# A change to a kernel

A Trainium2 kernel in raw Bass. Each change is traced through the code before it is run; then its result is given, and at the end why.

## The inputs

From the reference program:

~~~python
kernel_name = 'mk_xattn_ffn_d1_seqx_r4_db7af0'
~~~

The reference program's inputs, by name, type and shape:

~~~text
x: float32 [8, 256, 256]
ctx_1024: float32 [8, 77, 256]
itok_BxS_0_1023: int32 [8, 256]
itok_BxS2_0_2047: int32 [8, 77]
L0_xattn_q1_w: float32 [256, 256]
L0_xattn_q2_w: float32 [256, 256]
L0_xattn_kv1_w: float32 [512, 256]
L0_xattn_kv2_w: float32 [512, 256]
L0_xattn_proj_w: float32 [256, 256]
L0_xattn_proj_b: float32 [256]
L0_xattn_norm_w: float32 [256]
L0_xattn_lambda_1: float32 [1, 16, 1, 1]
L0_xattn_lambda_2: float32 [1, 16, 1, 1]
L0_ffn_gate_w: float32 [8, 256]
L0_ffn_gate_up_proj: float32 [8, 2048, 256]
L0_ffn_down_proj: float32 [8, 256, 1024]
~~~

## The kernel

This version passes the check below. Parts that the changes do not touch are left out, as marked.

~~~python
from contextlib import ExitStack
import numpy as np
import concourse.bass as bass
from concourse import mybir
F32 = mybir.dt.float32
BF16 = mybir.dt.bfloat16
F16 = mybir.dt.float16
I32 = mybir.dt.int32
U32 = mybir.dt.uint32
ALU = mybir.AluOpType
ACT = mybir.ActivationFunctionType
AX = mybir.AxisListType
P = 128
B, S, D = 8, 256, 256
SK = 77
H, HD = 16, 16
E, FF = 8, 1024
T = B * S
TT = T // P
TPB = S // P
KC = D // P
FC = FF // P
CAP = 512
SUB = CAP // P
NS = (2 * T + E * (CAP - 1)) // CAP
NTP = NS * SUB
CANDS = (288, 304, 320, 352, 384, 448, CAP)
NM = (T - 1) // CANDS[0]
SCALE = HD ** -0.5
VW = HD + 1
W1N, W2N = KC * 2 * FF, FC * D
EW = 2 * (W1N + W2N)
CH = 1024
NCH = (W1N + W2N) // CH
EARLY = 4
STG = 2
ATT = [*range(EARLY * NCH), E * NCH - 2, E * NCH - 1]
LATE = [(n, half * CH // 2) for n in range(EARLY * NCH, E * NCH - 2) for half in range(2)]
LSTG = 4
UNITS = (2, 10, 1, 1, 2, 1)
NU = sum(UNITS)
FILL = [FC * s + c for s, chunks in enumerate(((1, 2, 5, 6), (3,), (1, 3, 5, 6, 7), (1, 3, 5, 6, 7), (1, 2, 3, 5, 6, 7), (1, 2, 3, 5, 6, 7))) for c in chunks]
FILL_HI = [k - 1 if k >= 2 * FC and k % FC == 1 else k for k in FILL]
JL = 4
RG = 4
def moe_attention_kernel(nc, x, ctxT, wqT, wkT, wvT, projT, proj_b, norm_w, lam1, lam2, gateT, w1, w2, out):
    ctx = ExitStack()
    with ctx:
        def sb(name, shape, dt):
            return ctx.enter_context(nc.sbuf_tensor(name, shape, dt))
        def sem(name):
            return ctx.enter_context(nc.semaphore(name))
        WE = sb("WE", [P, E, EW], BF16)
        FB = sb("FB", [P, 26624 // 2], BF16)
        identf = sb("identf", [P, P], F32)
        ident = identf[:, :].bitcast(BF16).rearrange("p (n two) -> p n two", two=2)[:, :, 1]
        slot_tok = sb("slot_tok", [P, NTP], I32)
        slot_w = sb("slot_w", [P, NTP], F32)
        slot_at = sb("slot_at", [1, 2 * NS], I32)
        def carver(flat, limit):
            at = [0]
            def take(n, dt=F32, parts=P):
                size = n * (2 if dt in (BF16, F16) else 4) // 2
                size += size % 2
                v = flat[0:parts, at[0]:at[0] + size]
                at[0] += size
                assert at[0] <= limit, (at[0], limit)
                return v if dt == BF16 else v.bitcast(dt)
            return take
# ... lines 70 to 76 left out
        VWP = H * VW + 16
# ... lines 78 to 112 left out
        after = carver(tail, 2 * W1N)
# ... lines 114 to 155 left out
        xg = [ffb(2 * D, BF16) for _ in range(2)]
        xgT = [ffb(4 * CAP, BF16).rearrange("p (c n) -> p c n", c=4) for _ in range(2)]
        hid = [ffb(CAP) for _ in range(2)]
        hT = [ffb(2 * CAP, BF16).rearrange("p (s n) -> p s n", s=2) for _ in range(3)]
        yT = ffb(KC * CAP).rearrange("p (k n) -> p k n", k=KC)
        y_sb = [ffb(D) for _ in range(2)]
        spare = carver(FB[:, 7680:13312], 5632)
        pr = [tail[:, 2 * W1N + 1024 * n:2 * W1N + 1024 * (n + 1)].bitcast(F32) for n in range(4)] + [spare(512) for _ in range(4)]
        late_stage = [tail[:, 2 * W1N + CH * n:2 * W1N + CH * (n + 1)].bitcast(F32) for n in range(LSTG)]
        stage = [FB[:, 3072 + 2 * CH * n:3072 + 2 * CH * (n + 1)].bitcast(F32) for n in range(STG)]
        logits = FB[:, 7168:7168 + 2 * TT * E].bitcast(F32).rearrange("p (t e) -> p t e", t=TT)
        banks = ctx.enter_context(nc.psum_tensor("bank", [P, 8, 512], F32))
        bank = [banks[:, i, :] for i in range(8)]
        sc_bank, st_bank, v_bank, ot_bank = bank[0:2], bank[2:4], bank[4:6], bank[4]
        A5, A6, A7 = bank[5], bank[6], bank[7]
        up_bank, turn_bank = [bank[0:2], bank[2:4]], bank[7]
        first_bank = bank[6], bank[7], bank[5], bank[0]
        def y_bank(s, kc):
            return bank[4 + (KC * s + kc) % 3]
        QROWS = 3 * HD + 2
        qd = [nc.dram_tensor(f"q_parts{p}", [2, QROWS, H, S], BF16, kind="Internal").ap() for p in range(2)]
        kd = nc.dram_tensor("k_parts", [2, 3 * HD, H, B * SK], BF16, kind="Internal").ap()
        xs = nc.dram_tensor("x_parts", [T + SUB * P, 2 * D], BF16, kind="Internal").ap()
        wd = nc.dram_tensor("w_parts", [P, 2 * W2N], BF16, kind="Internal").ap()
        const_ready = sem("const_ready")
        ctx_in = sem("ctx_in")
        kvw_in = sem("kvw_in")
# ... lines 183 to 256 left out
        xg_turned = [sem(f"xg_turned{p}") for p in range(2)]
        g_mm = sem("g_mm")
# ... lines 259 to 265 left out
        y_ready = sem("y_ready")
# ... lines 267 to 273 left out
        split_out = sem("split_out")
        parked_in = sem("parked_in")
        late_in = [sem(f"late_in{p}") for p in range(LSTG)]
        late_hi = sem("late_hi")
        neg_ready = sem("neg_ready")
        diff_mm = sem("diff_mm")
        diff_ready = sem("diff_ready")
        late_lo = sem("late_lo")
        y_out = [sem(f"y_out{p}") for p in range(2)]
        xg_in = [sem(f"xg_in{p}") for p in range(2)]
        xg_first = [sem(f"xg_first{p}") for p in range(2)]
        block = ctx.enter_context(nc.Block())
        PE_PLAN = (
            ("DT", 0, -1), ("S", 2, 0), ("SC", 2, 1), ("S", 3, 0), ("X2", 0, -2), ("SC", 3, 1), ("S", 4, 0), ("S", 5, 0), ("PV", 0, 0),
            ("OT", 0, -1), ("S", 6, 0), ("S", 7, 0), ("SC", 4, 1), ("SC", 5, 1), ("DT", 1, -1), ("PJ", 0, -1), ("SC", 6, 1), ("S", 8, 0),
            ("S", 9, 0), ("SC", 7, 1), ("PV", 1, 0), ("XT", 0, 3), ("LG", 0, -2), ("SC", 8, 1), ("SC", 9, 1), ("X2", 1, -2), ("S", 10, 0),
            ("S", 11, 0), ("SC", 10, 1), ("Q", 0, 3), ("SC", 11, 1), ("OT", 1, -1), ("S", 12, 0), ("PV", 2, 0), ("S", 13, 0), ("PJ", 1, -1),
            ("MT", 0, 1), ("S", 14, 0), ("S", 15, 0), ("LG", 1, -2), ("Q", 1, 3), ("PV", 3, 0), ("SC", 0, 2), ("S", 0, 1), ("S", 1, 1), ("SC", 1, 2))
        ACT_PLAN = (
# ... lines 293 to 296 left out
        DVE_PLAN = (
# ... lines 298 to 301 left out
        POOL_PLAN = (
            ("L", 9, -1), ("L", 10, -1), ("L", 11, -1), ("L", 0, 0), ("RM", 1, -2), ("L", 1, 0), ("L", 2, 0), ("R2", 0, -2), ("R2", 1, -2),
            ("L", 3, 0), ("RS", 0, 3), ("L", 4, 0), ("L", 5, 0), ("L", 6, 0), ("L", 7, 0), ("RS", 1, 3), ("RM", 0, -1), ("L", 8, 0))
        SP_PLAN = (
            ("QI", 1, 1), ("OX", 0, -3), ("OX", 1, -3), ("W", 2, 0), ("QOH", 0, 2), ("OO", 0, -2), ("XD", 0, -1), ("QOL", 0, 2), ("W", 0, 1),
            ("OO", 1, -2), ("QOH", 1, 2), ("QOL", 1, 2), ("XA", 0, 4), ("W", 1, 1), ("QI", 0, 2), ("SH", 0, 1))
        FIRST = {"XT": 3, "XC": 3, "Q": 2, "QH": 2, "QL": 2, "QOH": 2, "QOL": 2, "QI": 2, "LS": 3, "RS": 3, "LN": 3, "XA": 4, "SC": 1,
                 "MX": 1, "W": 0}
        SPLIT_FIRST = 2
        def steps(plan):
            for b in range(-4, B + 3):
                for kind, i, ahead in plan:
                    if FIRST.get(kind, 0) <= b + ahead < B:
                        yield kind, i, b + ahead
        def piece_of(b, w):
            n = SPLIT_FIRST + 3 * b + w
            return n if n < len(ATT) else None
        def score_group(g):
            u, t = g // 2, g % 2
            return t, range(3 * u, min(3 * u + 3, H))
        def piece(n):
            e, c = n // NCH, n % NCH
            if c < W1N // CH:
                return w1[e, :, c * CH:(c + 1) * CH], c * CH, W1N
            c -= W1N // CH
            return w2[e, :, c * CH:(c + 1) * CH], 2 * W1N + c * CH, W2N
        def parts(n):
            _, o, apart = piece(ATT[n])
            if n >= EARLY * NCH:
                return split[n % 2][:, 0, :], split[n % 2][:, 1, :]
            e = n // NCH
            return WE[:, e, o:o + CH], WE[:, e, o + apart:o + apart + CH]
        def late_parts(j):
            n, at = LATE[j]
            _, o, apart = piece(n)
            return [WE[:, n // NCH, x + at:x + at + CH // 2] for x in (o, o + apart)]
        def gathered(c):
            return y_sb[c % 2].bitcast(BF16) if 2 <= c < 4 else xg[c % 2]
        @block.sync
        def _(sp):
            def load_x(b):
                if 2 * b > 0:
                    sp.wait_ge(xn_ready, 2 * b)
                sp.dma_start(xa, x[b * S:(b + 1) * S, :].rearrange("(t p) n -> p t n", p=P)).then_inc(xa_in, 16)
            load_x(0)
            for k in range(KC):
                sp.dma_start(wk_sb[:, k, :], wkT[k * P:(k + 1) * P, :]).then_inc(kvw_in, 16)
                sp.dma_start(ctx_sb[:, k, :], ctxT[k * P:(k + 1) * P, :]).then_inc(ctx_in, 16)
# ... lines 350 to 361 left out
            def load_piece(n):
                if n >= STG:
                    sp.wait_ge(w_lo, 4 * (n - STG + 1))
                sp.dma_start(stage[n % STG], piece(ATT[n])[0]).then_inc(stage_in[n % STG], 16)
            def park_piece(n):
                sp.wait_ge(w_lo, 4 * (n + 1))
                for i in range(2):
                    o = i * W2N + (n - EARLY * NCH) * CH
                    sp.dma_start(wd[:, o:o + CH], split[n % 2][:, i, :]).then_inc(split_out, 16)
            def load_late(j):
                n, at = LATE[j]
                if j < LSTG:
                    sp.wait_ge(pv_mm, H * B)
                elif j < LSTG + NU:
                    sp.wait_ge(diff_mm, j - LSTG + 1)
                else:
                    sp.wait_ge(late_lo, j - LSTG - NU + 1)
                if j == NU:
                    sp.wait_ge(xgt_mm, SUB)
                sp.dma_start(late_stage[j % LSTG], piece(n)[0][:, at:at + CH // 2]).then_inc(late_in[j % LSTG], 16)
            def stack_out(dst, r, parts, a, done):
                rows = dst[a, r * HD:(r + 1) * HD].rearrange("d (j half) n -> j d (half n)", half=2)
                src = parts[:, 2 * a:2 * a + 2, :].rearrange("p m n -> p (m n)")
                sp.dma_start(rows, src).then_inc(done, 16)
            def queries_out(b, a):
                if b >= 2:
                    for half in range(2):
                        sp.wait_ge(qst_in[b % 2][half], 32 * (b // 2))
                sp.wait_ge(qh_ready, 2 * b + a + 1)
                stack_out(qd[b % 2], 0, qh, a, qd_out)
                stack_out(qd[b % 2], 1, qh, a, qd_out)
            def queries_lo_out(b, a):
                sp.wait_ge(ql_ready, 2 * b + a + 1)
                stack_out(qd[b % 2], 2, ql, a, qd_out)
            def queries_in(b, half):
                heads = slice(half * H // 2, (half + 1) * H // 2)
                if b >= 2:
                    sp.wait_ge(st_mm, H * (b - 2) + (half + 1) * H // 2)
                for a in range(2):
                    if b == 0:
                        sp.dma_start(kst[0][64 * a:64 * a + 2 * HD, heads, a * SK:(a + 1) * SK],
                                     kd[a, 0:2 * HD, heads, 0:SK]).then_inc(kst_in[0][half], 16)
                        sp.dma_start(kst[0][64 * a + 2 * HD:64 * a + 3 * HD, heads, a * SK:(a + 1) * SK],
                                     kd[a, 0:HD, heads, 0:SK]).then_inc(kst_in[0][half], 16)
                    else:
                        sp.dma_start(kst[b % 2][64 * a:64 * a + 3 * HD, heads, a * SK:(a + 1) * SK],
                                     kd[a, :, heads, b * SK:(b + 1) * SK]).then_inc(kst_in[b % 2][half], 16)
                sp.wait_ge(qd_out, 96 * (b + 1))
                for a in range(2):
                    sp.dma_start(qst[b % 2][64 * a:64 * a + QROWS, heads, :], qd[b % 2][a, :, heads, :]).then_inc(qst_in[b % 2][half], 16)
            def shifts(b):
                sp.wait_ge(mT_ready, b + 1)
                for a in range(2):
                    sp.dma_start(qst[b % 2][64 * a + 48:64 * a + 50, :, :], mT[2 * H * a:2 * H * (a + 1), :]).then_inc(m_in, 16)
# ... lines 416 to 481 left out
            def turn_tile(s, i):
                c = SUB * s + i
                sp.wait_ge(xg_in[c % 2], 16 * (c // 2))
                if s >= 2:
                    sp.wait_ge(g_mm, FC * (s - 1))
                sp.dma_start(xgT[s % 2][:, :, i * P:(i + 1) * P], xg[c % 2].rearrange("p (k f) -> p k f", k=4), transpose=True).then_inc(xg_turned[c % 2], 16)
            def park_in():
                sp.wait_ge(split_out, 64)
                sp.wait_ge(late_lo, len(LATE) - NU)
                sp.dma_start(WE[:, E - 1, 2 * W1N:EW], wd).then_inc(parked_in, 16)
            due = [FILL[j - NU - LSTG] if j >= NU + LSTG else 0 for j in range(len(LATE))]
# ... lines 493 to 504 left out
        def _(pool):
            pool_count = [0]
            def step(ins, n=pool_count):
                ins.then_inc(pool_step, 1)
                n[0] += 1
                pool.wait_ge(pool_step, n[0])
            step(nc.gpsimd.memset(identf[:, :], 0.0))
            nc.gpsimd.affine_select(out=identf[:, :], in_=identf[:, :], compare_op=ALU.not_equal, fill=1.0, base=0,
                                    pattern=[[-1, P]], channel_multiplier=1).then_inc(const_ready, 1)
            step(nc.gpsimd.memset(negh, -0.5))
            def lo_part(n, quarter):
                hi, lo = parts(n)
                c = slice(quarter * CH // 4, (quarter + 1) * CH // 4)
                pool.wait_ge(w_hi, n + 1)
                nc.gpsimd.tensor_tensor(lo[:, c], stage[n % STG][:, c], hi[:, c], ALU.subtract).then_inc(w_lo, 1)
            def routing_constants():
                pool.wait_ge(v_ready, B)
                pool.wait_ge(kd_out, 16 * 6)
                step(nc.gpsimd.memset(r_ones, 1.0))
                nc.gpsimd.iota(r_rank, [[0, TT], [-1, E]], base=E, channel_multiplier=0, allow_small_or_imprecise_dtypes=True).then_inc(rconst_ready, 1)
                nc.gpsimd.iota(r_iota, [[1, P]], base=0, channel_multiplier=0, allow_small_or_imprecise_dtypes=True).then_inc(rconst_ready, 1)
                nc.gpsimd.iota(r_tok, [[P, TT]], base=1, channel_multiplier=1, allow_small_or_imprecise_dtypes=True).then_inc(rconst_ready, 1)
                nc.gpsimd.iota(r_pad.rearrange("p (s i) -> p s i", i=SUB), [[0, NS], [P, SUB]], base=T + 1, channel_multiplier=1, allow_small_or_imprecise_dtypes=True).then_inc(rconst_ready, 1)
                nc.gpsimd.affine_select(out=r_before, in_=r_ones, compare_op=ALU.is_gt, fill=0.0, base=0,
                                        pattern=[[1, P]], channel_multiplier=-1).then_inc(rconst_ready, 1)
# ... lines 530 to 534 left out
            def add_epsilon(w, t, src, src_sem, k, mul, eps, done):
                pool.wait_ge(src_sem, k + 1)
                nc.gpsimd.tensor_scalar(veps[:, w, t:t + 1], src, mul, eps, ALU.mult, ALU.add).then_inc(done, 1)
            def inverse_root(w, t, src_sem, k, done):
                pool.wait_ge(src_sem, k + 1)
                nc.gpsimd.tensor_tensor(rstd[:, w, t:t + 1], veps[:, w, t:t + 1], negh[:, 0:1], ALU.pow).then_inc(done, 1)
            def ln1(b):
                for t in range(TPB):
                    add_epsilon(0, t, mv[:, 0, t, 1:2], ln1_stats, TPB * b + t, 1.0, 1e-5, ln1_var)
                    inverse_root(0, t, ln1_var, TPB * b + t, ln1_rstd)
            ln1(0)
            pool.wait_ge(xn_ready, TPB)
            nc.gpsimd.memset(qst[1].rearrange("p h q -> p (h q)").bitcast(F32), 0.0).then_inc(stack1_ready, 1)
            step(nc.gpsimd.memset(kst[1].rearrange("p h n -> p (h n)").bitcast(F32), 0.0))
            nc.gpsimd.memset(kst[1][32:64, :, 0:SK], 1.0).then_inc(stack1_ready, 1)
            nc.gpsimd.memset(kst[1][96:128, :, SK:2 * SK], 1.0).then_inc(stack1_ready, 1)
            pool.wait_ge(stack1_ready, 3)
            ln1(1)
            ln1(2)
# ... lines 554 to 569 left out
            for i in range(TPB):
                pool.wait_ge(xm_out[i], 16 * B)
                pool.wait_ge(x2_out[i], 16 * B)
            pool.wait_ge(idx_ready, 1)
            def gather(c):
                if c in (4, 5):
                    pool.wait_ge(xgt_mm, c - 3)
                if c >= 6:
                    pool.wait_ge(xg_turned[c % 2], 16 * (c // 2 - 2))
                pool.indirect_dma_start(out=gathered(c), out_offset=None, in_=xs,
                                        in_offset=bass.IndirectOffsetOnAxis(ap=slot_tok[:, c:c + 1].bitcast(U32), axis=0),
                                        ).then_inc((xg_first if 2 <= c < 4 else xg_in)[c % 2], 16)
            def scatter(c):
                pool.wait_ge(y_ready, c + 1)
                if c >= SUB and c % SUB == 0:
                    for p in range(2):
                        pool.wait_ge(y_out[p], 8 * c)
                pool.indirect_dma_start(out=out, out_offset=bass.IndirectOffsetOnAxis(ap=slot_tok[:, c:c + 1].bitcast(U32), axis=0),
                                        in_=y_sb[c % 2], in_offset=None, compute_op=ALU.add).then_inc(y_out[c % 2], 16)
            for c in range(SUB + 2):
                gather(c)
            for s in range(NS):
                if s + 1 < NS:
                    gather(SUB * (s + 1) + 2)
                    gather(SUB * (s + 1) + 3)
                if s > 0:
                    scatter(SUB * (s - 1))
                    scatter(SUB * (s - 1) + 1)
                if s + 2 < NS:
                    gather(SUB * (s + 2))
                    gather(SUB * (s + 2) + 1)
                if s > 0:
                    scatter(SUB * (s - 1) + 2)
                    scatter(SUB * (s - 1) + 3)
            for i in range(SUB):
                scatter(SUB * (NS - 1) + i)
            for p in range(2):
                pool.wait_ge(y_out[p], 8 * NTP)
        @block.scalar
        def _(act):
            def hi_part(n):
                act.wait_ge(stage_in[n % STG], 16 * (n // STG + 1))
                if n == EARLY * NCH:
                    act.wait_ge(v_ready, B)
                    act.wait_ge(kd_out, 16 * 6)
                nc.scalar.activation(parts(n)[0], stage[n % STG], ACT.Copy).then_inc(w_hi, 1)
            def xnT_copy(b):
                act.wait_ge(xt_mm, b + 1)
                if 2 * b > 0:
                    act.wait_ge(q_mm, 2 * b)
                nc.scalar.activation(xnT.rearrange("p k n -> p (k n)"), A6[:, :], ACT.Copy).then_inc(xnT_ready, 1)
            def q_hi(b, a):
                act.wait_ge(q_mm, 2 * b + a + 1)
                if 96 * b > 0:
                    act.wait_ge(qd_out, 96 * b)
                nc.scalar.activation(qh[:, 2 * a:2 * a + 2, :].rearrange("p m n -> p (m n)"), (A6, A7)[a][:, :], ACT.Copy).then_inc(qh_ready, 1)
            def mt_copy(b):
                act.wait_ge(mt_mm, b + 1)
                if 32 * b > 0:
                    act.wait_ge(m_in, 32 * b)
                nc.scalar.activation(mT[0:64, :], A6[0:64, 0:S // 2].bitcast(BF16), ACT.Copy).then_inc(mT_ready, 1)
            def exp(b, h):
                n = b * H + h
                act.wait_ge(st_mm, n + 1)
                if n >= 8:
                    act.wait_ge(pv_mm, 4 * (n // 4 - 1))
                nc.scalar.activation(pr[n % 8][0:SK, :], st_bank[h % 2][0:SK, :], ACT.Exp).then_inc(p_ready, 1)
            def ots_copy(b, g):
                act.wait_ge(pv_mm, H * b + 4 * g + 4)
                if TPB * b > 0:
                    act.wait_ge(dt_mm, TPB * b)
                nc.scalar.activation(ots[:, g, :], ot_bank[:, :], ACT.Copy).then_inc(ots_ready, 1)
            def square(n, i):
                act.wait_ge(o_ready, n + 1)
                if n > 0:
                    act.wait_ge(ss_ready, n)
                nc.scalar.activation(sq_junk, o_sb[:, i, :], ACT.Square, accum_out=sumsq[:, i:i + 1]).then_inc(ss_ready, 1)
            def oT_copy(n):
                act.wait_ge(otr_mm, n + 1)
                if n > 0:
                    act.wait_ge(pj_mm, n)
                nc.scalar.activation(oT, A5[:, 0:KC * P], ACT.Copy).then_inc(oT_ready, 1)
            def x2_hi(b, i):
                act.wait_ge(x2_ready, TPB * b + i + 1)
                if b > 0:
                    act.wait_ge(x2_out[i], 16 * b)
                nc.scalar.activation(x2s[:, i, 0, :], x2[:, i, :], ACT.Copy).then_inc(x2h_ready, 1)
            def x2T_copy(n):
                act.wait_ge(x2t_mm, n + 1)
                if n > 0:
                    act.wait_ge(lg_mm, n)
                nc.scalar.activation(x2T, A7[:, 0:KC * P], ACT.Copy).then_inc(x2T_ready, 1)
            xnT_copy(0)
            for m in range(4):
                act.wait_ge(kv_mm, m + 1)
                for n in range(2):
                    w = B * SK // 2
                    nc.scalar.activation(kh[:, m, n * w:(n + 1) * w], bank[2 * m + n][:, 0:w], ACT.Copy, scale=SCALE).then_inc(kh_ready, 1)
            for a in range(2):
                q_hi(0, a)
# ... lines 670 to 675 left out
            def late_hi_part(j):
                act.wait_ge(late_in[j % LSTG], 16 * (j // LSTG + 1))
                nc.scalar.activation(late_parts(j)[0], late_stage[j % LSTG], ACT.Copy).then_inc(late_hi, 1)
            def difference(j):
                act.wait_ge(diff_mm, j + 1)
                nc.scalar.activation(late_parts(j)[1], bank[(3, 4)[j % 2]][:, :], ACT.Copy).then_inc(diff_ready, 1)
            act.wait_ge(kd_out, 16 * 6)
            for kind, i, b in steps(ACT_PLAN):
# ... lines 684 to 704 left out
            def xgT_copy(i):
                act.wait_ge(xgt_mm, i + 1)
                nc.scalar.activation(xgT[0][:, :, i * P:(i + 1) * P], first_bank[i][:, 0:2 * P].bitcast(BF16).rearrange("p (c n) -> p c n", c=4),
                                     ACT.Copy).then_inc(xgT_by_act, 1)
# ... lines 709 to 720 left out
            nc.scalar.activation(sq_junk[:, 0:1], sq_junk[:, 1:2], ACT.Silu)
            def silu(k):
                act.wait_ge(g_mm, k + 1)
                if k >= 2:
                    act.wait_ge(lo_ready, k - 1)
                nc.scalar.activation(hid[k % 2], up_bank[k % 2][0][:, :], ACT.Silu).then_inc(sil_ready, 1)
            def hidden_hi(k):
                act.wait_ge(h_ready, k + 1)
                if k >= 3:
                    act.wait_ge(d_mm, k - 2)
                nc.scalar.activation(hT[k % 3][:, 0, :], hid[k % 2], ACT.Copy).then_inc(hi_ready, 1)
            def yT_copy(s, kc):
                act.wait_ge(d_mm, FC * (s + 1))
                if s > 0:
                    act.wait_ge(yt_mm, 2 * s)
                nc.scalar.activation(yT[:, kc, :], y_bank(s, kc)[:, :], ACT.Copy).then_inc(yT_ready[kc], 1)
            act.wait_ge(idx_ready, 1)
            for s in range(NS):
                for c in range(FC):
                    k = FC * s + c
                    if k > 0:
                        hidden_hi(k - 1)
                    silu(k)
                    if c in (1, 2) and s > 0:
                        yT_copy(s - 1, c - 1)
                    if k in FILL_HI:
                        late_hi_part(NU + FILL_HI.index(k))
            hidden_hi(FC * NS - 1)
            yT_copy(NS - 1, 0)
        @block.vector
        def _(dve):
            count = [0]
            def step(ins):
                count[0] += 1
                ins.then_inc(dve_step, 1)
                dve.wait_ge(dve_step, count[0])
            def ln1_stats_of(b):
                dve.wait_ge(xa_in, 16 * (b + 1))
                for t in range(TPB):
                    if b > 0:
                        dve.wait_ge(xn_ready, TPB * b)
                    step(nc.vector.bn_stats(bn[:, 0, t, :], xa[:, t, :]))
                    nc.vector.bn_aggr(mv[:, 0, t, :], bn[:, 0, t, :]).then_inc(ln1_stats, 1)
            def ln1_norm(b):
                for t in range(TPB):
                    dve.wait_ge(ln1_rstd, TPB * b + t + 1)
                    if b > 0:
                        dve.wait_ge(xt_mm, b)
                    nc.vector.tensor_scalar(xn[:, t, :], xa[:, t, :], mv[:, 0, t, 0:1], rstd[:, 0, t:t + 1],
                                            ALU.subtract, ALU.mult).then_inc(xn_ready, 1)
            for n in range(3):
                nc.vector.memset(bank[n][:, (462, 462, 308)[n]:512], 0.0).then_inc(bank_ready, 1)
            ln1_stats_of(0)
            ln1_norm(0)
# ... lines 775 to 789 left out
            def q_lo(b, a):
                dve.wait_ge(qh_ready, 2 * b + a + 1)
                m = slice(2 * a, 2 * a + 2)
                nc.vector.tensor_tensor(ql[:, m, :].rearrange("p m n -> p (m n)"), (A6, A7)[a][:, :], qh[:, m, :].rearrange("p m n -> p (m n)"),
                                        ALU.subtract).then_inc(ql_ready, 1)
            def maxima(b, g):
                t, heads = score_group(g)
                k = len(heads)
                dve.wait_ge(sc_mm, 12 * b + g + 1)
                nc.vector.tensor_reduce(mx[:, t, :, heads[0]:heads[0] + k].rearrange("p a h -> p h a"),
                                        sc_bank[g % 2][:, 0:2 * SK * k].rearrange("p (h a k) -> p h a k", a=2, k=SK), AX.X, ALU.max).then_inc(mx_ready, 1)
            def negate(b):
                dve.wait_ge(mx_ready, 12 * (b + 1))
                if b > 0:
                    dve.wait_ge(mt_mm, b)
                src = mx.rearrange("p t a h -> p (t a) h")
                hi, lo = (mneg.rearrange("p t a s h -> p (t a) s h")[:, :, k, :] for k in range(2))
                step(nc.vector.tensor_scalar(hi, src, -1.0, None, ALU.mult))
                nc.vector.scalar_tensor_tensor(out=lo, in0=src, scalar=-1.0, in1=hi,
                                               op0=ALU.mult, op1=ALU.subtract).then_inc(mneg_ready, 1)
# ... lines 810 to 820 left out
            for k in range(KC):
                nc.vector.tensor_scalar(pj_sb[:, k, :], pj_sb[:, k, :], normw[:, k:k + 1], None, ALU.mult).then_inc(pj_ready, 1)
            step(nc.vector.tensor_tensor(lams[:, 2, :], lams[:, 1, :], lams[:, 0, :], ALU.subtract))
            step(nc.vector.tensor_scalar(lams[:, 2, :], lams[:, 2, :], -0.1, None, ALU.add))
# ... lines 825 to 889 left out
            def bc(v, n):
                return v.unsqueeze(2).broadcast_to([P, v.shape[1], n])
# ... lines 892 to 894 left out
            for c, m in ((0, r_m1), (1, r_m2)):
# ... lines 896 to 902 left out
                if c == 0:
                    step(nc.vector.scalar_tensor_tensor(out=r_two, in0=r_oh[0], scalar=-3.0e38, in1=logits, op0=ALU.mult, op1=ALU.add))
                    prev = r_two
            nc.vector.tensor_tensor(r_mask.rearrange("p e t -> p t e"), r_oh[0], r_oh[1], ALU.add).then_inc(route_m, 1)
            dve.wait_ge(route_a, 1)
            step(nc.vector.tensor_scalar(r_w[:, 0:TT], r_exp, 1.0, None, ALU.add))
# ... lines 909 to 918 left out
            J = len(CANDS)
# ... lines 920 to 949 left out
            step(nc.vector.tensor_copy(r_pos, halves(r_posi)))
            dve.wait_ge(w_lo, 4 * len(ATT))
            for q in range(RG):
                G = 2 * TT // JL // RG
                g = slice(q * G, (q + 1) * G)
                def spread(v, n):
                    return v[:, g, :].unsqueeze(2).broadcast_to([P, G, n, JL])
                step(nc.vector.tensor_tensor(here[:, g], r_cols[:, 0:NTP, :].unsqueeze(1).broadcast_to([P, G, NTP, JL]), spread(r_tile, NTP), ALU.is_equal))
                nc.vector.tensor_tensor(oneh[:, g], r_cols.unsqueeze(1).broadcast_to([P, G, P, JL]), spread(r_pos, P), ALU.is_equal).then_inc(route_t, 1)
                nc.vector.tensor_tensor(rtab[:, g, 0], here[:, g], spread(r_toks, NTP), ALU.mult).then_inc(route_t, 1)
            dve.wait_ge(route_mm, 2)
            toks = bank[2][:, 0:NTP]
            step(nc.vector.scalar_tensor_tensor(out=r_free, in0=toks, scalar=0.0, in1=r_pad, op0=ALU.is_equal, op1=ALU.mult))
            nc.vector.scalar_tensor_tensor(out=slot_tok[:, :], in0=toks, scalar=-1.0, in1=r_free, op0=ALU.add, op1=ALU.add).then_inc(idx_ready, 1)
            for q in range(RG):
                g = slice(q * G, (q + 1) * G)
                for k, v in ((1, halves(r_wh)), (2, halves(r_wl))):
                    nc.vector.tensor_tensor(rtab[:, g, k], here[:, g], spread(v, NTP), ALU.mult).then_inc(route_w, 1)
            every = lambda v: v.unsqueeze(1).broadcast_to([P, NS, E])
            slot_no = bc(r_iota[:, 0:NS], E)
# ... lines 970 to 980 left out
            step(nc.vector.tensor_reduce(r_lenf, r_left, AX.X, ALU.add))
            nc.vector.tensor_scalar(slot_at[:, NS:2 * NS], r_lenf[0:1, :], 1.0, float(CAP), ALU.max, ALU.min).then_inc(slots_ready, 1)
            dve.wait_ge(route_mm, 3)
            step(nc.vector.tensor_copy(r_tab.rearrange("p k n -> p (k n)"), bank[1][:, 0:2 * NTP]))
            nc.vector.tensor_tensor(slot_w[:, :], r_tab[:, 0, :], r_tab[:, 1, :], ALU.add).then_inc(w_ready, 1)
            for i in (1, 3):
                dve.wait_ge(xgt_mm, i + 1)
                nc.vector.tensor_copy(xgT[0][:, :, i * P:(i + 1) * P],
                                      first_bank[i][:, 0:2 * P].bitcast(BF16).rearrange("p (c n) -> p c n", c=4)).then_inc(xgT_by_dve, 1)
            def hidden(k):
                dve.wait_ge(sil_ready, k + 1)
                nc.vector.tensor_tensor(hid[k % 2], hid[k % 2], up_bank[k % 2][1][:, :], ALU.mult).then_inc(h_ready, 1)
            def hidden_lo(k):
                dve.wait_ge(hi_ready, k + 1)
                nc.vector.tensor_tensor(hT[k % 3][:, 1, :], hid[k % 2], hT[k % 3][:, 0, :], ALU.subtract).then_inc(lo_ready, 1)
            def yT_copy(s):
                dve.wait_ge(d_mm, FC * (s + 1))
                if s > 0:
                    dve.wait_ge(yt_mm, 2 * s)
                nc.vector.tensor_copy(yT[:, 1, :], y_bank(s, 1)[:, :]).then_inc(yT_ready[1], 1)
            def result(c):
                dve.wait_ge(yt_mm, c // 2 + 1)
                if c >= 2:
                    dve.wait_ge(y_out[c % 2], 16 * (c // 2))
                nc.vector.tensor_scalar(y_sb[c % 2], turn_bank[:, c % 2 * D:(c % 2 + 1) * D], slot_w[:, c:c + 1], None, ALU.mult).then_inc(y_ready, 1)
            def late_lo_part(j):
                dve.wait_ge(late_hi, j + 1)
                hi, lo = late_parts(j)
                nc.vector.tensor_tensor(lo, late_stage[j % LSTG], hi, ALU.subtract).then_inc(late_lo, 1)
            for s in range(NS):
                for c in range(FC):
                    k = FC * s + c
                    if k > 0:
                        hidden_lo(k - 1)
                    hidden(k)
                    if c in (4, 5, 7) and s > 0:
                        result(SUB * (s - 1) + (4, 5, 7).index(c))
                    if c == 0 and s > 1:
                        result(SUB * (s - 1) - 1)
                    if k in FILL:
                        late_lo_part(NU + FILL.index(k))
            hidden_lo(FC * NS - 1)
            yT_copy(NS - 1)
            for c in range(SUB * (NS - 1) - 1, NTP):
                result(c)
        @block.tensor
        def _(pe):
            taken = {5: None, 6: None, 7: None}
            def bank_for(n, sem_name, value):
                if taken[n]:
                    pe.wait_ge(*taken[n])
                taken[n] = (sem_name, value)
                return bank[n]
            pe.wait_ge(const_ready, 1)
            def transposed_x(b):
                pe.wait_ge(xn_ready, TPB * (b + 1))
                A = bank_for(6, xnT_ready, b + 1)
                for k in range(KC):
                    for t in range(TPB):
                        ins = nc.tensor.transpose(A[:, k * S + t * P:k * S + (t + 1) * P], xn[:, t, k * P:(k + 1) * P], identf[:, :])
                ins.then_inc(xt_mm, 1)
            def queries(b, a):
                pe.wait_ge(wq_in, 16 * KC)
                pe.wait_ge(xnT_ready, b + 1)
                A = bank_for(6 + a, ql_ready, 2 * b + a + 1)
                for half in range(2):
                    m = 2 * a + half
                    for k in range(KC):
                        ins = nc.tensor.matmul(A[:, half * S:(half + 1) * S], wq_sb[:, k, m * P:(m + 1) * P], xnT[:, k, :],
                                               start=(k == 0), stop=(k == KC - 1))
                ins.then_inc(q_mm, 1)
            def scores_for_max(b, g):
# ... lines 1053 to 1055 left out
                if g % 4 == 0 and g < 8:
                    pe.wait_ge(qst_in[b % 2][g // 4], 32 * (b // 2 + 1))
                    pe.wait_ge(kst_in[b % 2][g // 4], 32 * (b // 2 + 1) + (32 if b % 2 == 0 else 0))
                if 12 * b + g - 1 > 0:
                    pe.wait_ge(mx_ready, 12 * b + g - 1)
# ... lines 1061 to 1064 left out
            def transposed_max(b):
                pe.wait_ge(mneg_ready, b + 1)
                A = bank_for(6, mT_ready, b + 1)
                for t in range(TPB):
                    ins = nc.tensor.transpose(A[0:64, t * 64:(t + 1) * 64].bitcast(BF16), mneg[:, t].rearrange("p a s h -> p (a s h)"), ident[:, :])
                ins.then_inc(mt_mm, 1)
            def scores(b, h):
                n = H * b + h
                if h == 0:
                    pe.wait_ge(m_in, 32 * (b + 1))
                if n - 1 > 0:
                    pe.wait_ge(p_ready, n - 1)
                for a in range(2):
                    ins = nc.tensor.matmul(st_bank[h % 2][0:SK, a * S:(a + 1) * S], kst[b % 2][:, h, a * SK:(a + 1) * SK], qst[b % 2][:, h, :],
                                           start=True, stop=True)
                ins.then_inc(st_mm, 1)
            def weighted_values(b, g):
                n = 4 * b + g
                if n == 0:
                    pe.wait_ge(v_ready, B)
                    pe.wait_ge(vp_ready, 2)
                if n > 0:
                    pe.wait_ge(ots_ready, n)
                pe.wait_ge(p_ready, 4 * n + 4)
                for i in range(4):
                    h = 4 * g + i
                    nc.tensor.matmul(ot_bank[32 * i:32 * i + 32, :], vp[0:SK, b, h * VW:h * VW + 32], pr[(4 * n + i) % 8][0:SK, :],
                                     start=True, stop=True).then_inc(pv_mm, 1)
            def heads_to_tokens(n, i):
                pe.wait_ge(ots_ready, 4 * (n // TPB) + 4)
                for a in range(2):
                    A = bank_for(5 + a, o_ready, n + 1)
                    for g in range(4):
                        c = a * S + i * P
                        ins = nc.tensor.transpose(A[:, g * P:(g + 1) * P], ots[:, g, c:c + P], identf[:, :])
                ins.then_inc(dt_mm, 1)
            def turned(src, src_sem, n, done, bank_no, taken_by):
                pe.wait_ge(src_sem, n + 1)
                A = bank_for(bank_no, taken_by, n + 1)
                for k in range(KC):
                    ins = nc.tensor.transpose(A[:, k * P:(k + 1) * P], src[:, k * P:(k + 1) * P], identf[:, :])
                ins.then_inc(done, 1)
            def product(src, src_sem, n, weights, width, done, bank_no, taken_by):
                pe.wait_ge(src_sem, n + 1)
                A = bank_for(bank_no, taken_by, n + 1)
                for k in range(KC):
                    ins = nc.tensor.matmul(A[:, 0:width], src[:, k * P:(k + 1) * P], weights[:, k, :], start=(k == 0), stop=(k == KC - 1))
                ins.then_inc(done, 1)
# ... lines 1113 to 1145 left out
            def differences(n):
                for j in range(unit[0], unit[0] + n):
                    if j == 0:
                        pe.wait_ge(neg_ready, 1)
                        pe.wait_ge(ots_ready, 4 * B)
                    if j >= 2:
                        pe.wait_ge(diff_ready, j - 1)
                    pe.wait_ge(late_hi, j + 1)
                    to = bank[(3, 4)[j % 2]][:, :]
                    nc.tensor.matmul(to, identf[:, :], late_stage[j % LSTG], start=True, stop=False)
                    nc.tensor.matmul(to, nident, late_parts(j)[0], start=False, stop=True).then_inc(diff_mm, 1)
                unit[0] += n
# ... lines 1158 to 1184 left out
            nc.tensor.matmul(bank[0][:, 0:P], r_before, mask, start=True, stop=True)
            nc.tensor.matmul(bank[1][:, 0:P], r_ones, mask, start=True, stop=True).then_inc(route_mm, 1)
            differences(UNITS[1])
            for j in range(2 * TT):
# ... lines 1189 to 1205 left out
            def turned_rows(i):
                pe.wait_ge((xg_in if i < 2 else xg_first)[i % 2], 16)
                A = first_bank[i][:, 0:2 * P].bitcast(BF16)
                for c in range(4):
                    ins = nc.tensor.transpose(A[:, c * P:(c + 1) * P], gathered(i)[:, c * P:(c + 1) * P], ident[:, :])
                ins.then_inc(xgt_mm, 1)
            clamped = "the vector engine bounds the table by min and max before it stores it"
            def slot_table():
                _, v = nc.values_load_multi_w_load_instructions(slot_at[0:1, :], engines=[pe.engine], min_val=0, max_val=(E - 1) * EW,
                                                                skip_runtime_bounds_check_because=clamped)
                return v[0:NS], [nc.s_assert_within(n, 1, CAP, skip_runtime_bounds_check_because=clamped) for n in v[NS:2 * NS]]
            def set_length(s):
                pe.move_shape([long[s % 2]], [[(1, length[s])]])
            def up(s, c, at):
                k = FC * s + c
                if c == 0:
                    if s == 0:
                        pe.wait_ge(xgT_by_act, 2)
                        pe.wait_ge(xgT_by_dve, 2)
                    else:
                        for i in range(2):
                            pe.wait_ge(xg_turned[i], 32 * s)
                    if EARLY < s < E:
                        pe.wait_ge(late_lo, min((s - EARLY + 1) * 2 * NCH, len(LATE)) - NU)
                    if s == E - 1:
                        pe.wait_ge(parked_in, 16)
                if k == 1:
                    pe.wait_ge(diff_ready, NU)
                if k >= 2:
                    pe.wait_ge(h_ready, k - 1)
                terms = [(kc, wpart, part) for kc in range(KC) for wpart, part in ((0, 0), (0, 1), (1, 0))]
                for gu in range(2):
                    to = up_bank[k % 2][gu][:, :].shape_from_register(long[s % 2])
                    for z, (kc, wpart, part) in enumerate(terms):
                        o = wpart * W1N + kc * 2 * FF + gu * FF + c * P
                        ins = nc.tensor.matmul(to, wf[:, bass.ds(at + o, P)], xgT[s % 2][:, 2 * part + kc, :].shape_from_register(long[s % 2]),
                                               start=(z == 0), stop=(z == len(terms) - 1))
                ins.then_inc(g_mm, 1)
            def down(s, c, at):
                k = FC * s + c
                pe.wait_ge(lo_ready, k + 1)
                for kc in range(KC):
                    before = KC * s + kc - 3
                    if c == 0 and before >= 0:
                        pe.wait_ge(yT_ready[before % KC], before // KC + 1)
                    to = y_bank(s, kc)[:, :].shape_from_register(long[s % 2])
                    for wpart, part in ((0, 0), (0, 1), (1, 0)):
                        o = 2 * W1N + wpart * W2N + c * D + kc * P
                        first = c == 0 and wpart == 0 and part == 0
                        last = c == FC - 1 and wpart == 1
                        ins = nc.tensor.matmul(to, wf[:, bass.ds(at + o, P)], hT[k % 3][:, part, :].shape_from_register(long[s % 2]),
                                               start=first, stop=last, skip_group_check=True)
                ins.then_inc(d_mm, 1)
            def turned_result(s, half):
                for kc in range(KC):
                    pe.wait_ge(yT_ready[kc], s + 1)
                if 2 * s + half > 0:
                    pe.wait_ge(y_ready, 2 * (2 * s + half))
                for i in range(2):
                    r = (2 * half + i) * P
                    for kc in range(KC):
                        ins = nc.tensor.transpose(turn_bank[:, i * D + kc * P:i * D + (kc + 1) * P], yT[:, kc, r:r + P], identf[:, :])
                ins.then_inc(yt_mm, 1)
            differences(UNITS[4])
            turned_rows(0)
            turned_rows(1)
            differences(UNITS[5])
            turned_rows(2)
            pe.wait_ge(slots_ready, 1)
            at, length = slot_table()
            set_length(0)
            turned_rows(3)
            pe.wait_ge(w_ready, 1)
            pe.wait_ge(w_lo, 4 * EARLY * NCH)
            for s in range(NS):
                for c in range(FC):
                    up(s, c, at[s])
                    if c >= 2:
                        down(s, c - 2, at[s])
                    elif s > 0:
                        down(s - 1, FC - 2 + c, at[s - 1])
                    if c in (3, 6) and s > 0:
                        turned_result(s - 1, c // 6)
                    if c == 3 and s + 1 < NS:
                        set_length(s + 1)
            down(NS - 1, FC - 2, at[NS - 1])
            down(NS - 1, FC - 1, at[NS - 1])
            turned_result(NS - 1, 0)
            turned_result(NS - 1, 1)
_SHAPES = {"x": (T, D), "ctxT": (D, B * SK), "wqT": (D, 2 * D), "wkT": (D, 2 * D), "wvT": (D, D), "projT": (D, D),
           "proj_b": (D,), "norm_w": (D, 1), "lam1": (H,), "lam2": (H,), "gateT": (D, E), "w1": (E, P, W1N), "w2": (E, P, W2N)}
def kernel(**inputs):
    import concourse.bacc as _bacc
    from concourse.bass_utils import run_bass_kernel_spmd as _run
    a = {k: np.asarray(v) for k, v in inputs.items()}
    cont = np.ascontiguousarray
    kv1, kv2 = a["L0_xattn_kv1_w"], a["L0_xattn_kv2_w"]
    def by_half(w1, w2):
        return np.stack([w1, w2]).reshape(2, H // 2, 2, HD, D).transpose(4, 0, 2, 1, 3).reshape(D, 2 * D)
# ... lines 1305 to 1320 left out
    args = [nc.dram_tensor(n, shape, F32, kind="ExternalInput").ap() for n, shape in _SHAPES.items()]
    out = nc.dram_tensor("out", (T + SUB * P, D), F32, kind="ExternalOutput").ap()
# ... lines 1323 to 1326 left out
~~~

## The check

Each version is built for the chip and then run in the instruction-level simulator with its race detector on. The run must end, and the outputs must be finite and agree with the reference within bounds. A version can fail by a data race, a semaphore race, a deadlock, NaN or inf, wrong values, a read of memory that it has not written, or a refusal by the build. The simulator fills memory that was never written with NaN and refuses most reads of bytes that still belong to an earlier tile.

## Change 1, to the kernel above

~~~diff
--- before.py
+++ after.py
@@ -39,9 +39,12 @@
 LSTG = 4
 UNITS = (2, 10, 1, 1, 2, 1)
 NU = sum(UNITS)
-FILL = [FC * s + c for s, chunks in enumerate(((1, 2, 5, 6), (3,), (1, 3, 5, 6, 7), (1, 3, 5, 6, 7), (1, 2, 3, 5, 6, 7), (1, 2, 3, 5, 6, 7))) for c in chunks]
-FILL_HI = [k - 1 if k >= 2 * FC and k % FC == 1 else k for k in FILL]
+FILL_OF = ((1, 2, 5), (), (3, 4, 5, 7), (3, 4, 5, 7), (1, 2, 3, 4, 5, 6, 7), (1, 2, 3, 4, 5, 6, 7), (1, 2))
+FILL = [FC * s + c for s, chunks in enumerate(FILL_OF) for c in chunks]
+FILL_HI = [k - (k >= 2 * FC) * {1: 1, 2: 1, 3: len(FILL_OF[k // FC]) == 4}.get(k % FC, 0) for k in FILL]
 JL = 4
+LAST = NTP - SUB
+LAG = 3
 RG = 4
 def moe_attention_kernel(nc, x, ctxT, wqT, wkT, wvT, projT, proj_b, norm_w, lam1, lam2, gateT, w1, w2, out):
     ctx = ExitStack()
@@ -170,6 +173,8 @@
         A5, A6, A7 = bank[5], bank[6], bank[7]
         up_bank, turn_bank = [bank[0:2], bank[2:4]], bank[7]
         first_bank = bank[6], bank[7], bank[5], bank[0]
+        def turned_bank(n):
+            return {2 * NS - 3: y_bank(NS - 2, 1), 2 * NS - 1: bank[0]}.get(n, turn_bank)
         def y_bank(s, kc):
             return bank[4 + (KC * s + kc) % 3]
         QROWS = 3 * HD + 2
@@ -280,6 +285,7 @@
         diff_ready = sem("diff_ready")
         late_lo = sem("late_lo")
         y_out = [sem(f"y_out{p}") for p in range(2)]
+        y_end = sem("y_end")
         xg_in = [sem(f"xg_in{p}") for p in range(2)]
         xg_first = [sem(f"xg_first{p}") for p in range(2)]
         block = ctx.enter_context(nc.Block())
@@ -337,6 +343,10 @@
             return [WE[:, n // NCH, x + at:x + at + CH // 2] for x in (o, o + apart)]
         def gathered(c):
             return y_sb[c % 2].bitcast(BF16) if 2 <= c < 4 else xg[c % 2]
+        def result_tile(c):
+            if LAST - 2 <= c < LAST:
+                return xgT[NS % 2][:, c % 2, :].bitcast(F32)
+            return xg[c % 2].bitcast(F32) if LAST <= c < LAST + 2 else y_sb[c % 2]
         @block.sync
         def _(sp):
             def load_x(b):
@@ -583,9 +593,11 @@
                 pool.wait_ge(y_ready, c + 1)
                 if c >= SUB and c % SUB == 0:
                     for p in range(2):
-                        pool.wait_ge(y_out[p], 8 * c)
+                        pool.wait_ge(y_out[p], 8 * c - 16 * (c == LAST))
+                if c == LAST:
+                    pool.wait_ge(y_end, 32)
                 pool.indirect_dma_start(out=out, out_offset=bass.IndirectOffsetOnAxis(ap=slot_tok[:, c:c + 1].bitcast(U32), axis=0),
-                                        in_=y_sb[c % 2], in_offset=None, compute_op=ALU.add).then_inc(y_out[c % 2], 16)
+                                        in_=result_tile(c), in_offset=None, compute_op=ALU.add).then_inc(y_end if LAST - 2 <= c < LAST + 2 else y_out[c % 2], 16)
             for c in range(SUB + 2):
                 gather(c)
             for s in range(NS):
@@ -604,7 +616,8 @@
             for i in range(SUB):
                 scatter(SUB * (NS - 1) + i)
             for p in range(2):
-                pool.wait_ge(y_out[p], 8 * NTP)
+                pool.wait_ge(y_out[p], 8 * (NTP - 4))
+            pool.wait_ge(y_end, 64)
         @block.scalar
         def _(act):
             def hi_part(n):
@@ -738,11 +751,11 @@
             for s in range(NS):
                 for c in range(FC):
                     k = FC * s + c
+                    silu(k)
                     if k > 0:
                         hidden_hi(k - 1)
-                    silu(k)
-                    if c in (1, 2) and s > 0:
-                        yT_copy(s - 1, c - 1)
+                    if c in (2, 3) and s > 0:
+                        yT_copy(s - 1, c - 2)
                     if k in FILL_HI:
                         late_hi_part(NU + FILL_HI.index(k))
             hidden_hi(FC * NS - 1)
@@ -1000,9 +1013,16 @@
                 nc.vector.tensor_copy(yT[:, 1, :], y_bank(s, 1)[:, :]).then_inc(yT_ready[1], 1)
             def result(c):
                 dve.wait_ge(yt_mm, c // 2 + 1)
-                if c >= 2:
+                if LAST <= c < LAST + 2:
+                    dve.wait_ge(xg_turned[c % 2], 32 * (NS - 1))
+                elif c >= LAST + 2:
+                    dve.wait_ge(y_out[c % 2], 16 * (c // 2 - 2))
+                elif LAST - 2 <= c < LAST:
+                    dve.wait_ge(g_mm, FC * (NS - 1))
+                elif c >= 2:
                     dve.wait_ge(y_out[c % 2], 16 * (c // 2))
-                nc.vector.tensor_scalar(y_sb[c % 2], turn_bank[:, c % 2 * D:(c % 2 + 1) * D], slot_w[:, c:c + 1], None, ALU.mult).then_inc(y_ready, 1)
+                turned = turned_bank(c // 2)[:, c % 2 * D:(c % 2 + 1) * D]
+                nc.vector.tensor_scalar(result_tile(c), turned, slot_w[:, c:c + 1], None, ALU.mult).then_inc(y_ready, 1)
             def late_lo_part(j):
                 dve.wait_ge(late_hi, j + 1)
                 hi, lo = late_parts(j)
@@ -1010,18 +1030,21 @@
             for s in range(NS):
                 for c in range(FC):
                     k = FC * s + c
+                    hidden(k)
                     if k > 0:
                         hidden_lo(k - 1)
-                    hidden(k)
-                    if c in (4, 5, 7) and s > 0:
-                        result(SUB * (s - 1) + (4, 5, 7).index(c))
-                    if c == 0 and s > 1:
-                        result(SUB * (s - 1) - 1)
+                    if c in (5, 6) and 0 < s < NS - 1:
+                        result(SUB * (s - 1) + c - 5)
+                    if c in (0, 1) and s > 1:
+                        result(SUB * (s - 2) + 2 + c)
+                    if c in (5, 6) and s == NS - 1:
+                        result(SUB * (s - 1) + 2 * (c - 5))
+                        result(SUB * (s - 1) + 2 * (c - 5) + 1)
                     if k in FILL:
                         late_lo_part(NU + FILL.index(k))
             hidden_lo(FC * NS - 1)
             yT_copy(NS - 1)
-            for c in range(SUB * (NS - 1) - 1, NTP):
+            for c in range(LAST, NTP):
                 result(c)
         @block.tensor
         def _(pe):
@@ -1259,12 +1282,12 @@
             def turned_result(s, half):
                 for kc in range(KC):
                     pe.wait_ge(yT_ready[kc], s + 1)
-                if 2 * s + half > 0:
+                if 2 * s + half > 0 and turned_bank(2 * s + half) is turn_bank:
                     pe.wait_ge(y_ready, 2 * (2 * s + half))
                 for i in range(2):
                     r = (2 * half + i) * P
                     for kc in range(KC):
-                        ins = nc.tensor.transpose(turn_bank[:, i * D + kc * P:i * D + (kc + 1) * P], yT[:, kc, r:r + P], identf[:, :])
+                        ins = nc.tensor.transpose(turned_bank(2 * s + half)[:, i * D + kc * P:i * D + (kc + 1) * P], yT[:, kc, r:r + P], identf[:, :])
                 ins.then_inc(yt_mm, 1)
             differences(UNITS[4])
             turned_rows(0)
@@ -1280,16 +1303,18 @@
             for s in range(NS):
                 for c in range(FC):
                     up(s, c, at[s])
-                    if c >= 2:
-                        down(s, c - 2, at[s])
+                    if c >= LAG:
+                        down(s, c - LAG, at[s])
                     elif s > 0:
-                        down(s - 1, FC - 2 + c, at[s - 1])
-                    if c in (3, 6) and s > 0:
-                        turned_result(s - 1, c // 6)
+                        down(s - 1, FC - LAG + c, at[s - 1])
+                    if c == 4 and s > 0:
+                        turned_result(s - 1, 0)
+                    if c == (7 if s < NS - 1 else 5) and s > 0:
+                        turned_result(s - 1, 1)
                     if c == 3 and s + 1 < NS:
                         set_length(s + 1)
-            down(NS - 1, FC - 2, at[NS - 1])
-            down(NS - 1, FC - 1, at[NS - 1])
+            for c in range(FC - LAG, FC):
+                down(NS - 1, c, at[NS - 1])
             turned_result(NS - 1, 0)
             turned_result(NS - 1, 1)
 _SHAPES = {"x": (T, D), "ctxT": (D, B * SK), "wqT": (D, 2 * D), "wkT": (D, 2 * D), "wvT": (D, D), "projT": (D, D),
~~~

### Trace

1. Hunks in order.
- Constants: FILL and FILL_HI are rebuilt from FILL_OF. LAST and LAG are new.
- `turned_bank`: chooses among bank 7, `y_bank(NS-2,1)` and bank 0.
- `y_end`: a new semaphore.
- `result_tile`: y_sb, xgT[NS%2] or xg.
- Pool scatter: the waits, the source tile, the incremented semaphore and the final waits change.
- ACT: silu(k) moves before hidden_hi(k-1). yT_copy moves to c 2, 3.
- DVE result: waits, source bank and destination tile change.
- DVE loop: hidden(k) moves before hidden_lo(k-1), and the result positions change.
- PE: turned_result gets its bank and a conditional wait. down lags by 3. turned_result moves to c 4 and c 7 (c 5 in the last slot).

2. Constants. NS = (4096+4088)//512 = 15, NTP = 60, LAST = 56, FC = 8, KC = 2, NU = 17. LATE has 22*2 = 44 entries, so 27 are left for FILL. The new FILL_OF has 3+0+4+4+7+7+2 = 27. FILL is 1,2,5; 19,20,21,23; 27,28,29,31; 33..39; 41..47; 49,50. FILL_HI is 1,2,5; 18,20,21,23; 26,28,29,31; 32,33,35..39; 40,41,43..47; 48,49. All values are distinct, so `FILL_HI.index(k)` visits every j once in order, and each hi comes no later than its lo.

3. Do late weights still arrive before their slot? `min((s - EARLY + 1) * 2 * NCH, len(LATE)) - NU` gives 7, 19 and 27 at s = 5, 6, 7. By the end of s = 4 there are 18 lo parts, by the end of s = 5 there are 25, and at k = 50 there are 27. The s = 7 wait is met before up(7,0), k = 56. A load of j waits for late_lo j-4, always several k earlier. The SP loop that uses `due` is left out, as is the place where `park_in` is called. park_in now waits for k = 50 instead of k = 47. It would block if queued ahead of turn_tile(6), which the printed lines do not show.

4. Does the new ACT/DVE order cycle? silu(k) waits lo_ready >= k-1, that is hidden_lo(k-2). DVE issues that after hidden(k-1), and ACT has already issued silu(k-1) and hidden_hi(k-2). hidden(k) needs silu(k), now ahead of hidden_hi(k-1). hidden_lo(k-1) waits hi_ready >= k, from hidden_hi(k-1), whose h_ready >= k comes from hidden(k-1). There is no cycle. For memory, silu(k) overwrites hid[k%2] only once hidden_lo(k-2) has read it, and that one waited for hidden_hi(k-2). Both readers are closed.

5. Does LAG = 3 fit three hT buffers? hidden_hi(k) waits d_mm >= k-2, which is down(k-3). PE issues down(k-3) right after up(k), and ACT reaches hidden_hi(k) after silu(k+1). up(k+1) waits h_ready >= k, from hidden(k-1), which is independent of hidden_hi(k). down(k-3) waits lo_ready >= k-2, from hidden_lo(k-3), issued after hidden(k-2). This moves forward. At the tail, downs 5, 6, 7 are issued after up(14,7), so all 120 d_mm increments occur.

6. Does the length register change too early? `set_length(s + 1)` writes long[(s+1)%2], which down(s-1, ...) also uses. Those downs are chunks 5, 6, 7 at c = 0, 1, 2, and set_length comes at c = 3 on the same engine. It is the tightest order that works.

7. y banks. yT_copy(s-1,0) is at ACT c = 2, and d_mm >= 8s comes from down(s-1,7) issued after up(s,2). down(s,0) at c = 3 waits for `before` = 2s-3 and 2s-2. The latter is yT_ready[0] >= s, from that same copy, which does not depend on down(s,0). Its other wait, yt_mm >= 2(s-1), was met at c = 7 of slot s-1. turned_result(s-1,0) at c = 4 waits for both copies, the second at ACT c = 3. This closes.

8. Result order on DVE. s = 1: c 5, 6 give 0, 1. s = 2: c 0, 1 give 2, 3, then 4, 5. s = 13 ends with 48, 49. s = 14: c 0, 1 give 50, 51; c 5 gives 52, 53; c 6 gives 54, 55. Then come 56..59. No index is skipped, so y_ready counts match. turned_result(s-1,0) waits y_ready >= 4(s-1), met at DVE (s,1). Half 1 waits 4(s-1)+2, met at DVE (s,6), before PE c = 7 needs it. Bank 7 is not overwritten while read.

9. Pool order. gather(4(s+1)+2) follows scatter(4(s-2)+3), whose result is now at DVE (s,1). That needs up(s,1) only, while the gather is needed by up(s+1,0). result at (s,5) needs the scatter of 4(s-2)+2, issued in Pool trip s-1 after a gather that needs turn_tile(s,2), itself waiting g_mm >= 8(s-1). No loop forms.

10. Is bank 4 free for n = 27? y_bank(13,1) is bank[4 + 27%3] = bank 4. Slot 14 uses indices 28 and 29, banks 5 and 6. Its last reader is yT_copy(13,1), and `pe.wait_ge(yT_ready[kc], s + 1)` covers it. n = 28 uses bank 7 and waits y_ready >= 56, with 54, 55 produced after yt_mm = 28, already issued at c = 5. n = 29 uses bank 0. Its last reader is silu(118), and down(14,7) waited lo_ready >= 120, which follows silu(119) on in-order ACT through hidden_hi(119). DVE then reads bank 7 or bank 4 while PE writes another bank. The Trainium skill (PSUM) puts collisions at the same bank and quadrant, so these are clear.

11. Are the new result tiles free, and of the right shape? For 54, 55: xgT[1][:, 0 or 1, :] is 512 BF16, or 256 F32 = D. The last reader is up(13,7), g_mm = 112 = FC*14, exactly the wait. The Trainium skill (TensorE) states that matmuls complete in program order. turn_tile(14) writes xgT[0]. For 56, 57: xg is 512 BF16, or 256 F32. The last readers are turn tiles 58, 59. Each parity reaches 28*16 = 448 = 32*14, the wait, which is a full DMA count. For 58, 59: y_sb was last read by scatters 52, 53, and 16*(29-2) = 432 = 27 scatters. y_sb, xg and xgT are SBUF, legal for a DVE write and an SWDGE read.

12. Semaphore counts. y_out gets c = 0..53, 27 per parity, then 58 and 59. At c = 56 the wait is 448-16 = 432, and y_end >= 32 is the full total of 54 and 55, with 56, 57 issued only afterwards. The Trainium skill (DMA) warns about two DMAs sharing a semaphore. Here each wait asks for everything issued, so partial increments cannot meet it early. result(58) asks 432 while scatter(58) cannot yet be issued. The final waits are 448 = 28 per parity and y_end 64. All match.

13. Is yT overwritten early at the end? yT_copy(14, ...) waits yt_mm >= 28, met by n = 27 at c = 5. n = 28 and 29 then read the new yT after yT_ready >= 15. `turned_bank(...) is turn_bank` compares the same list object bank[7], so the identity test works.

14. Weighing. No printed line yields a fault. The riskiest new access is PE's write to bank 4 for n = 27 with no y_ready wait, closed by yT_ready[1] >= 14 and slot 14 using banks 5 and 6. The remaining risk is a hang from the unprinted SP interleaving of park_in and late loads. The forecast is that the version runs to the end with correct values.

Verdict before the run: it passes the check (chance of passing: 84 in 100).

### Result

The version passed the check. It also gave the right result on a Trainium2 chip.

## Why change 1 passed

A near version failed with a semaphore race:

~~~text
SemaphoreRace: DVE (I-5175) waits for semaphore $216 y_out0 >= 432, which can be met by Pool (I-1642) (incremented it to 432) and also by Pool (I-1650) (incremented it to 448): on hardware the wait may pass after either.
~~~

From that version to this one:

~~~diff
--- before.py
+++ after.py
@@ -286,4 +286,5 @@
         late_lo = sem("late_lo")
         y_out = [sem(f"y_out{p}") for p in range(2)]
+        y_end = sem("y_end")
         xg_in = [sem(f"xg_in{p}") for p in range(2)]
         xg_first = [sem(f"xg_first{p}") for p in range(2)]
@@ -593,7 +594,9 @@
                 if c >= SUB and c % SUB == 0:
                     for p in range(2):
-                        pool.wait_ge(y_out[p], 8 * c)
+                        pool.wait_ge(y_out[p], 8 * c - 16 * (c == LAST))
+                if c == LAST:
+                    pool.wait_ge(y_end, 32)
                 pool.indirect_dma_start(out=out, out_offset=bass.IndirectOffsetOnAxis(ap=slot_tok[:, c:c + 1].bitcast(U32), axis=0),
-                                        in_=result_tile(c), in_offset=None, compute_op=ALU.add).then_inc(y_out[c % 2], 16)
+                                        in_=result_tile(c), in_offset=None, compute_op=ALU.add).then_inc(y_end if LAST - 2 <= c < LAST + 2 else y_out[c % 2], 16)
             for c in range(SUB + 2):
                 gather(c)
@@ -614,5 +617,6 @@
                 scatter(SUB * (NS - 1) + i)
             for p in range(2):
-                pool.wait_ge(y_out[p], 8 * NTP)
+                pool.wait_ge(y_out[p], 8 * (NTP - 4))
+            pool.wait_ge(y_end, 64)
         @block.scalar
         def _(act):
~~~

The easiest break is the reuse of `y_sb` by results 58 and 59. `dve.wait_ge(y_out[c % 2], 16 * (c // 2 - 2))` gives 432, meaning that the 27 scatters 0 to 52 of even parity are complete; 59 does the same for odd parity.

In the near version scatter 54 also incremented `y_out0`. Result 54 waits on `g_mm`, not on scatter 52, so both scatters can be in flight. The message says that 432 "can be met by" an instruction reaching 432 "and also by" one reaching 448. By the counts these are scatters 52 and 54, the 27th and 28th increments of 16 on `y_out0`.

The rule is in the message, and the Trainium skill (DMA) gives the mechanism: a DMA posts partial increments, so a later one can fill an earlier one's count.

Here `y_end if LAST - 2 <= c < LAST + 2 else y_out[c % 2]` removes 54 to 57 from `y_out`. Scatter 58 cannot supply the 432, because it needs result 58. `pool.wait_ge(y_end, 32)` drains 54 and 55 before 56 and 57 use the same semaphore. Before the change, result 54 itself waited for `y_out0` >= 432, so 54 could not overlap 52.

The trace in hindsight. Steps 11 and 12 decided it: the 432 wait, the 27 scatters per parity and the `y_end` totals recount correctly.

Step 3, "A load of j waits for late_lo j-4", is false below j = 21: `load_late` waits on `pv_mm` for j < 4 and on `diff_mm` for j 4 to 20.

Step 6, "It is the tightest order that works", is false: `down(s - 1, 7)` is issued at c = 2 before the `set_length` line, so c = 2 would also keep the order (not run).

Step 3 left the unprinted SP interleaving of `park_in` open. The simulator pass shows no deadlock there, and the chip run gave the right result.

To carry over. When a change lets a later DMA start before an earlier one on the same completion semaphore is known complete, check whether any wait for the earlier total can be filled by the later one. If it can, give the later DMA its own semaphore, or order it after that wait or after the increments that the wait counts, or let the wait ask for the full total of both.
